# A change to a kernel

A Trainium2 kernel in Tile. Each change is traced through the code before it is run; then its result is given, and at the end why.

## The inputs

From the reference program:

~~~python
kernel_name = 'mk_decoder_postln_d4_seqx_r8_d5ea24'
~~~

The reference program's inputs, by name, type and shape:

~~~text
x: float32 [32, 64, 128]
ctx_1024: float32 [32, 64, 128]
mask_1x1xSxS2_bk0: bool [1, 1, 64, 64]
mask_Bx1x1xS2_ik0: int32 [32, 1, 1, 64]
mask_1x1xSxS2_ik0: int32 [1, 1, 64, 64]
L0_attn_wq: float32 [128, 128]
L0_attn_bq: float32 [128]
L0_attn_wk: float32 [128, 128]
L0_attn_bk: float32 [128]
L0_attn_wv: float32 [128, 128]
L0_attn_bv: float32 [128]
L0_attn_wo: float32 [128, 128]
L0_attn_bo: float32 [128]
L0_xattn_Wq_c: float32 [128, 128]
L0_xattn_bq_c: float32 [128]
L0_xattn_Wk_s: float32 [128, 128]
L0_xattn_bk_s: float32 [128]
L0_xattn_Wv_s: float32 [128, 128]
L0_xattn_bv_s: float32 [128]
L0_xattn_Wq_s: float32 [128, 128]
L0_xattn_bq_s: float32 [128]
L0_xattn_Wk_c: float32 [128, 128]
L0_xattn_bk_c: float32 [128]
L0_xattn_Wv_c: float32 [128, 128]
L0_xattn_bv_c: float32 [128]
L0_xattn_Wg: float32 [128, 256]
L0_xattn_bg: float32 [128]
L0_ffn_wqkv: float32 [2, 128, 1536]
L0_ffn_q_scale: float32 [2, 64]
L0_ffn_k_scale: float32 [2, 64]
L0_ffn_wo: float32 [2, 512, 128]
L0_ffn_ln_g: float32 [2, 128]
L0_ffn_ln_b: float32 [2, 128]
L0_ffn_w1: float32 [2, 128, 682]
L0_ffn_b1: float32 [2, 682]
L0_ffn_w2: float32 [2, 341, 128]
L0_ffn_b2: float32 [2, 128]
L1_attn_wq: float32 [1024, 128]
L1_attn_w_kv_down: float32 [64, 128]
L1_attn_w_k_up: float32 [1024, 64]
L1_attn_w_v_up: float32 [1024, 64]
L1_attn_wo: float32 [128, 1024]
L1_xattn_Wq: float32 [128, 128]
L1_xattn_Wk: float32 [128, 128]
L1_xattn_Wv: float32 [128, 128]
L1_xattn_Wo: float32 [128, 128]
L1_xattn_bo: float32 [128]
L1_ffn_Wr: float32 [8, 128]
L1_ffn_br: float32 [8]
L1_ffn_W1: float32 [8, 512, 128]
L1_ffn_b1: float32 [8, 512]
L1_ffn_W2: float32 [8, 128, 512]
L1_ffn_b2: float32 [8, 128]
L2_attn_Wq: float32 [128, 128]
L2_attn_bq: float32 [128]
L2_attn_Wk: float32 [128, 128]
L2_attn_bk: float32 [128]
L2_attn_Wv: float32 [128, 128]
L2_attn_bv: float32 [128]
L2_attn_Wo: float32 [128, 128]
L2_attn_bo: float32 [128]
L2_xattn_Wq: float32 [128, 128]
L2_xattn_bq: float32 [128]
L2_xattn_Wk: float32 [128, 128]
L2_xattn_bk: float32 [128]
L2_xattn_Wv: float32 [128, 128]
L2_xattn_bv: float32 [128]
L2_xattn_Wo: float32 [128, 128]
L2_xattn_bo: float32 [128]
L2_ffn_gate_w: float32 [128, 8]
L2_ffn_gate_b: float32 [8]
L2_ffn_w1: float32 [8, 128, 512]
L2_ffn_b1: float32 [8, 512]
L2_ffn_w2: float32 [8, 512, 128]
L2_ffn_b2: float32 [8, 128]
L3_attn_Wq: float32 [128, 128]
L3_attn_bq: float32 [128]
L3_attn_Wk: float32 [128, 128]
L3_attn_bk: float32 [128]
L3_attn_Wv: float32 [128, 128]
L3_attn_bv: float32 [128]
L3_attn_Wo: float32 [128, 128]
L3_attn_bo: float32 [128]
L3_attn_token_positions: int32 [256]
L3_xattn_Wq: float32 [128, 128]
L3_xattn_bq: float32 [128]
L3_xattn_Wk: float32 [128, 128]
L3_xattn_bk: float32 [128]
L3_xattn_Wv: float32 [128, 128]
L3_xattn_bv: float32 [128]
L3_ffn_kernel: bfloat16 [128, 128]
L3_ffn_input_scale: float32 [1]
L3_ffn_kernel_scale: float32 [1]
L3_ffn_bias: bfloat16 [128]
~~~

## The kernel

This version passes the check below. Parts that the changes do not touch are left out, as marked.

~~~python
import math
from contextlib import ExitStack
import ml_dtypes
import numpy as np
import concourse.bass as bass
import concourse.tile as tile
from concourse import mybir
from concourse._compat import with_exitstack
F32 = mybir.dt.float32
BF16 = mybir.dt.bfloat16
I32 = mybir.dt.int32
U8 = mybir.dt.uint8
U32 = mybir.dt.uint32
# ... lines 14 to 16 left out
P = 128
B, S, D = 32, 64, 128
NT = B * S
NBLK = 4
TB = NT // NBLK
BPB = B // NBLK
TPB = TB // P
CAP = 80
NEXP = 8
NTT = NT // P
NTL = NTT + NEXP - 1
XR = D + 4
SORTED = NEXP * NT + NEXP * P - P
# ... lines 30 to 34 left out
def _constants():
# ... lines 36 to 53 left out
    pos = np.arange(S, dtype=f)
# ... lines 55 to 59 left out
    for name, th in (("r0", th0), ("r3", th3)):
        th = th.astype(f)[:, (p % 8) // 2].T
        cos, sin = np.cos(th), np.sin(th) * sgn8
        s8 = f(1.0 / math.sqrt(8))
# ... lines 64 to 72 left out
    half = np.arange(0, 64, 2, dtype=f)
    base = (half + f(0.4 * 64)) / f(1.4 * 64)
# ... lines 75 to 94 left out
        self.rows, self.n, self.at, self.pieces = rows, 0, {}, []
# ... lines 96 to 98 left out
        self.at[name] = (self.n, a.shape[1], a.shape[0])
# ... lines 100 to 106 left out
def _packs(i):
# ... lines 108 to 115 left out
    first = ("ident", "ident2", "causal", "head4", "r0")
# ... lines 117 to 120 left out
    def attn8(name, pre, names, rope=False, bias=True, out=True):
        wq, wk, wv, wo = (np.asarray(i[pre + n]) for n in names[:3] + (names[3] if out else names[2],))
        pc = dict(wq=wq.T, wk=wk.T, wv=wv.T)
        if out:
            pc["wo"] = wo.T
        if bias:
            bq, bk, bv = (np.asarray(i[pre + n]) for n in names[4:6] + ("bv",))
            pc.update(bq=col(bq), bk=col(bk), bv=col(bv))
        if rope:
            pc.update(wqs=wq[swap].T, wks=wk[swap].T, bqs=col(bq[swap]), bks=col(bk[swap]))
        pack(name, **pc)
# ... lines 132 to 170 left out
    row = lambda v: np.asarray(v).reshape(1, -1)
# ... lines 172 to 187 left out
    at = {n: pk.at for n, pk in packs.items()}
# ... lines 189 to 214 left out
def bc(ap, axis, n):
    ap = ap.unsqueeze(axis)
    shape = list(ap.shape)
    shape[axis] = n
    return ap.to_broadcast(shape)
# ... lines 220 to 222 left out
    def at(self, step, place, f):
        self.work.setdefault((step, place), []).append(f)
# ... lines 225 to 228 left out
class Decoder:
    def __init__(self, ctx, tc, ins, at, out):
        self.tc, self.nc, self.ins, self.at, self.out = tc, tc.nc, ins, at, out
# ... lines 232 to 239 left out
    def ps8(self, tag, name):
        n = 1024 if tag == "S" else 512
        return self.psum.tile([P, n], F32, tag=tag, name=name, bufs=self.BUFS8[tag])
    def sb(self, shape, tag, bufs, dt=F32):
        return self.work.tile(shape, dt, tag=tag, name=tag, bufs=bufs)
    def q2(self, shape, name, dt=F32):
        return self.work.tile(shape, dt, tag="q2", name=name, bufs=self.NQ[0])
    def q4(self, shape, name, dt=F32):
        return self.work.tile(shape, dt, tag="q4", name=name, bufs=self.NQ[1])
    def const(self, shape, name, dt=F32, bufs=1):
        return self.keep.tile(shape, dt, tag=name, name=name, bufs=bufs)
    def once(self, shape, name, dt=F32):
        return self.sb(shape, name, 1, dt)
    def load(self, tile_, src):
        self.nc.sync.dma_start(tile_, src)
    ROTATING = dict(
# ... lines 256 to 258 left out
    def load_pack(self, name):
        n = self.ins[name].shape[1]
        tag, bufs = self.ROTATING.get(name, ("w_" + name, 1))
# ... lines 262 to 265 left out
        src = self.ins[name]
        if src.shape[0] == 1:
            src = src[0].partition_broadcast(P)
        self.load(t[:, :n], src)
        return {k: t[:r if r > 1 else P, o : o + w] for k, (o, w, r) in self.at[name].items()}
    def mm(self, out, lhsT, rhs, start=True, stop=True):
        self.nc.tensor.matmul(out, lhsT=lhsT, rhs=rhs, start=start, stop=stop)
    def tt(self, out, a, b, op, eng=None):
        (eng or self.nc.vector).tensor_tensor(out=out, in0=a, in1=b, op=op)
    def setup(self):
# ... lines 276 to 278 left out
        self.xt, self.xT, self.xfull = [], [], [None] * NBLK
        w = {}
        w["l0a"] = self.load_pack("l0a")
        for b in range(NBLK):
            xT = self.const([P, TB], "xT", bufs=5)
# ... lines 284 to 305 left out
        self.ident = self.c["ident"]
# ... lines 307 to 309 left out
        nc.vector.tensor_copy(self.identb, self.c["ident"])
        self.causal = self.const([P, 64], "causal", BF16)
        nc.vector.tensor_copy(self.causal, self.c["causal"])
        self.ones = self.const([P, P], "ones")
        nc.gpsimd.memset(self.ones, 1.0)
        self.tokens = self.const([P, NTT], "tokens", I32)
# ... lines 316 to 328 left out
    def clear(self, sp, first):
        self.cleared = []
        zero = {}
        def start():
            z = zero[0] = self.q2([P, 3, XR], "zero")
            self.nc.gpsimd.memset(z, 0.0)
            self.nc.gpsimd.memset(z.bitcast(I32)[:, :, D:], 1 << 16)
        def part(dst, o, n, m, d):
# ... lines 337 to 340 left out
        parts = [(self.sorted_x, i * P * 15, 5, 3, XR) for i in range(9)]
# ... lines 342 to 344 left out
    def rstd(self, var, n):
        nc = self.nc
        r = self.sb([P, TPB], "rstd", 4)
        nc.gpsimd.tensor_scalar(r[:, :n], var, EPS, None, ALU.add)
        self.tt(r[:, :n], r[:, :n], self.nhalf[:, :n], ALU.pow, nc.gpsimd)
        return r
    def layernorm(self, z, last=False):
        nc = self.nc
        st = self.sb([P, TPB, 6], "bnst", 3)
        mv = self.sb([P, TPB, 2], "bnmv", 3)
# ... lines 355 to 366 left out
    def transposed(self, x):
        ps = self.ps("M", "xTps")
        for t in range(TPB):
            self.nc.tensor.transpose(ps[:, t * P : (t + 1) * P], x[:, t, :], self.ident)
        xT = self.const([P, TB], "xT", bufs=5)
        self.nc.scalar.copy(xT, ps)
        return xT
    def residual(self, x, row):
# ... lines 375 to 413 stand in the diff
        got = {}
        def proj(wname, x):
            ps = self.ps8("G", "proj")
            self.mm(ps, w[wname], x)
            return ps
        def turned(wname, bname, x, tab, o):
            ps, ps2 = proj(wname, x), proj(wname + "s", x)
            t1 = self.q2([P, TB], "rot")
            nc.vector.scalar_tensor_tensor(v3(o), v3(ps), w[bname], bc(tab[:, 0:64], 1, BPB), ALU.add, ALU.mult)
# ... lines 423 to 429 stand in the diff
                turned("wq", "bq", self.xT[blk], rope[:, 0:128], qT)
            elif "bq" in w:
                nc.scalar.activation(qT, proj("wq", self.xT[blk]), AF.Identity, bias=bqs, scale=scale)
            else:
                nc.scalar.mul(qT, proj("wq", self.xT[blk]), scale)
        def k_part():
            kT = self.q2([P, TB], "k8")
            if rope is not None:
                turned("wk", "bk", src(blk), rope[:, 128:256], kT)
            elif "bk" in w:
                nc.scalar.activation(kT, proj("wk", src(blk)), AF.Identity, bias=w["bk"], scale=1.0)
            else:
                nc.scalar.copy(kT, proj("wk", src(blk)))
# ... lines 443 to 449 stand in the diff
            p3 = self.ps8("G", "vps").rearrange("p (b h d) -> p b h d", h=8, d=8)
            wv = w["wv"].rearrange("p (h u d) -> p h u d", u=2, d=8)
            for b in range(BPB):
                for u in range(2):
                    self.mm(p3[64 * u : 64 * u + 64, b], x[:, b * S : (b + 1) * S], wv[:, :, u, :])
            v = got["v"] = self.v8[blk % 2]
# ... lines 456 to 462 stand in the diff
        ps = self.ps8("S", "s8")
        kind, m = mask[0], mask[0] and getattr(self, mask[1])
        for h in range(2):
            o = ps[:, h * 512 : (h + 1) * 512]
            o4 = o.rearrange("p (n h k) -> p n h k", n=2, k=S)
            g = 2 * gg + h
            if kind == "all":
                self.mm(o.rearrange("p (h k) -> p h k", k=S), self.identb, bc(m, 1, 8), True, False)
            elif kind == "batch":
# ... lines 472 to 487 left out
        mx = self.sb([P, 16], "mx8", 4)
# ... lines 489 to 493 left out
    def attn8_turn(self, pr):
        flat = pr.rearrange("p h k -> p (h k)")
        out = []
        for h in range(2):
            ps = self.ps8("G", "ptps").rearrange("p (n q) -> p n q", q=P)
            for j in range(4):
                c = (4 * h + j) * P
                self.nc.tensor.transpose(ps[:, j, :], flat[:, c : c + P], self.ident)
            o = self.q2([P, 4, P], "pT")
# ... lines 503 to 510 stand in the diff
            w = setup["w"] = self.w[name]
            setup["row"] = row
            if has_out and "bv" in w:
                ps = self.ps8("G", "bvps")
                self.mm(ps[:, 0:D], w["bv"].to_broadcast([P, P]), w["wo"])
                setup["row"] = self.sb([P, D], "borow", 2)
                self.tt(setup["row"], ps[:, 0:D], row, ALU.add)
            if rope is None and "bq" in w:
                setup["bqs"] = self.sb([P, 1], "bqs", 2)
# ... lines 520 to 526 stand in the diff
            blk, pp = divmod(m, 2)
            prs[n] = self.attn8_scores(blk, pp, gg, prep[blk][0], mask)
        def turn(n):
            pTs[n] = self.attn8_turn(prs.pop(n))
        def values(n):
            m, gg = divmod(n, 2)
            blk, pp = divmod(m, 2)
            if gg == 0:
                os_[m] = self.ps8("G", "o8")
# ... lines 536 to 550 left out
        def normal(m):
# ... lines 552 to 554 left out
            a = self.sb([P, 2, D], "a256", 3)
            self.tt(a.rearrange("p n (h d) -> p n h d", d=8), o3[:, :, :, 0:8], bc(rec, 3, 8), ALU.mult)
            os_[m] = a
        def turn_a(m):
            ps = self.ps8("G", "aT")
            a = os_.pop(m)
            for i in range(2):
                nc.tensor.transpose(ps[:, i * P : (i + 1) * P], a[:, i, :], self.ident)
# ... lines 563 to 572 stand in the diff
                ps = self.ps8("G", "y8")
                aT = os_.pop(m)
                for j in range(2):
# ... lines 576 to 589 stand in the diff
            sp.at(base + n + 2, 5, lambda n=n: values(n))
        for m in range(2 * NBLK):
# ... lines 592 to 597 stand in the diff
        st, cols = [{} for _ in range(NBLK)], {}
        def start():
            w = self.w[name]
            for n, b, f in (("hbg", "bg", 0.5), ("bqc", "bqc", s), ("bqs", "bqs", s)):
                cols[n] = self.once([P, 1], "c_" + n)
                nc.vector.tensor_scalar(cols[n], w[b], f, None, ALU.mult)
        def project(blk):
            w = self.w[name]
            xT, cT = self.xT[blk], self.ctxT[blk]
# ... lines 607 to 614 left out
        def values(blk):
            w = self.w[name]
            xT, cT = self.xT[blk], self.ctxT[blk]
# ... lines 618 to 625 left out
        def score(blk):
# ... lines 627 to 635 left out
            mx = self.sb([P, 8], "mx8", 4)
# ... lines 637 to 640 left out
            sm = self.sb([P, 8], "rec", 3)
# ... lines 642 to 657 left out
        def gate(blk):
# ... lines 659 to 677 left out
        for blk in range(NBLK):
# ... lines 679 to 684 left out
    def rope64(self, ps, cos, sin):
        s = ps.rearrange("p (c h d) -> p c h d", c=2, d=64)
        t1 = self.q4([P, 2, 8, 64], "turn")
# ... lines 688 to 699 left out
    def scores64(self, qT, kT, nh):
        nc = self.nc
        ps = self.ps8("S", "s64")
# ... lines 703 to 713 left out
        mx = self.sb([P, 2, nh], "mx8", 4)
# ... lines 715 to 720 left out
    def normal64(self, p3, nh):
        nc = self.nc
        sm = self.sb([P, 2 * nh], "rec", 3)
# ... lines 724 to 752 left out
    def tiles64(self, sp, first, n, project, twist, turn, nh, wo, done):
        st = {}
        ys = {}
        def start(i):
            st[i] = project(i)
        def rope(i):
# ... lines 759 to 790 left out
    def local_transformer(self, sp, base, names):
        nc = self.nc
        cur, tabs = {}, []
        def tables():
# ... lines 795 to 799 left out
        def shifted(l, blk):
            if l == 0:
                src, cur[l, blk] = self.xT[blk], self.xt[blk]
            else:
                src = self.ps8("G", "hps")
# ... lines 805 to 835 left out
        def twist(i, t):
            ps, rn = t
            tab = tabs[i // 16]
            full = lambda a: a.unsqueeze(2).to_broadcast([P, 2, 8, 64])
            t1 = self.rope64(ps, full(tab[:, :, 0, :]), full(tab[:, :, 1, :]))
# ... lines 841 to 849 left out
        def done(i, y):
# ... lines 851 to 856 left out
        def normed(l, blk):
# ... lines 858 to 863 left out
            st = self.sb([P, TPB, 6], "bnst", 3)
            mv = self.sb([P, TPB, 2], "bnmv", 3)
# ... lines 866 to 895 left out
        def second(l, blk):
            w, hs = self.w[names[l]], ff.pop((l, blk))
            x1 = x1s.pop((l, blk))
            xb = self.residual(x1, self.rows[f"l0f_b2{l}"])
# ... lines 900 to 920 left out
    def latent_attn(self, sp, base, name):
        nc = self.nc
        tab = self.c["r1"].rearrange("p (c s d) -> p c s d", c=2, d=64)
        lats, zs = {}, {}
# ... lines 925 to 929 left out
        def project(i):
            w = self.w[name]
            blk, t = divmod(i, TPB)
            xT, lat = self.xT[blk], lats[blk]
            tok = slice(t * P, (t + 1) * P)
            full = lambda a: a.unsqueeze(1).unsqueeze(1).to_broadcast([P, 2, 8, 64])
# ... lines 936 to 964 left out
        def done(i, y):
            blk, t = divmod(i, TPB)
            if t == 1:
                zs[blk] = self.q2([P, TPB, D], "z")
            r = slice(t - 1, t + 1)
            self.tt(zs[blk][:, r, :], y, self.xt[blk][:, r, :], ALU.add)
            if t == TPB - 1:
                self.norm(blk, zs.pop(blk), pool=False)
        self.tiles64(sp, base, 16, project, lambda i, t: t, turn, 8, lambda i: self.w[name]["wo"], done)
        for blk in range(NBLK):
            sp.at(base + 4 * blk - 1, 7, lambda blk=blk: latent(blk))
# ... lines 976 to 1022 stand in the diff
        ).ins
        for d in done:
            self.tc.declare_no_dep(i, d, reason="rows of different tokens")
        self.after(i, behind)
        done.append(i)
    def after(self, ins, done):
        dep = mybir.DependencyInfo(mybir.DependencyClass.Sync, mybir.DependencyReason.DATA)
        for d in done:
# ... lines 1031 to 1071 stand in the diff
        AHEAD = 3
        def fetch():
            big = self.big.rearrange("p (e n) -> p e n", e=NEXP)
# ... lines 1075 to 1082 stand in the diff
            whole = self.once([P, 8], "whole", I32)
            self.tt(whole, ps[:, 0:8], self.c["less1"], ALU.subtract)
            nc.vector.tensor_scalar(whole, whole, 7, 7, ALU.logical_shift_right, ALU.logical_shift_left)
            size = self.once([P, 8], "size")
            nc.vector.tensor_copy(size, whole)
            ends = [self.once([P, 8], f"ends{i}") for i in range(2)]
            cur = size
            for i, n in enumerate((1, 2, 4)):
# ... lines 1091 to 1101 left out
            rows = self.once([P, NTL], "tile_rows")
# ... lines 1103 to 1107 left out
            for j in range(NTL):
                if j % 3 == 0:
                    xg[j // 3] = self.q2([P, 3, XR], "xsorted")
                row = number(1, j, SORTED - P, mybir.EngineType.SP)
# ... lines 1112 to 1114 left out
        def number(i, j, most, engine):
# ... lines 1116 to 1119 left out
        def weights(j):
# ... lines 1121 to 1127 left out
        def turn(j):
            ps = self.ps8("G", "xsT")
            nc.tensor.transpose(ps[:, 0:P], xg[j // 3][:, j % 3, 0:D], self.ident)
            xT = self.sb([P, P], "xsT", 3)
# ... lines 1132 to 1146 left out
        def second(j):
# ... lines 1148 to 1158 left out
        def tile_(j):
            if j == 0:
                turn(0)
                turn(1)
            if j + 2 < NTL:
                turn(j + 2)
            hidden(j)
            if j:
# ... lines 1167 to 1176 stand in the diff
        self.routed(
# ... lines 1178 to 1191 stand in the diff
        NS = NEXP * CAP
        wts = [self.big[:, e * EROW : (e + 1) * EROW] for e in range(NEXP)]
        def fetch():
            for e, w in enumerate(wts):
# ... lines 1196 to 1208 stand in the diff
                n = min(3, NEXP - g)
                xg[g // 3] = self.q2([P, 3, XR], "chosen")
                self.load_after(xg[g // 3][0:CAP, 0:n, :], v[:, g : g + n, :], k["done"])
        def turn(e):
            ps = self.ps8("G", "xsT")
            nc.tensor.transpose(ps[:, 0:CAP], xg[e // 3][0:CAP, e % 3, 0:D], self.ident[0:CAP, 0:CAP])
            st[e] = self.sb([P, P], "xsT", 3)[:, 0:CAP]
            nc.scalar.copy(st[e], ps[:, 0:CAP])
# ... lines 1217 to 1224 left out
        def second(e):
# ... lines 1226 to 1235 left out
        def tile_(e):
            if e == 0:
                turn(0)
                turn(1)
            if e + 2 < NEXP:
                turn(e + 2)
            hidden(e)
            if e:
# ... lines 1244 to 1253 stand in the diff
                nc.vector.scalar_tensor_tensor(
                    z[b][:, t, :], z[b][:, t, :], k["gate"][:, n : n + 1], self.xt[b][:, t, :], ALU.mult, ALU.add
                )
            self.norm(b, z.pop(b), False if b else "both")
        self.routed(
# ... lines 1259 to 1268 stand in the diff
    def masks(self):
        nc = self.nc
        m8 = self.q2([P, S], "m1_u8", U8)
        for r in range(2):
            self.load(m8[64 * r : 64 * r + 64, :], self.ins["m1"])
        self.mask1 = self.const([P, S], "mask1", BF16)
        nc.vector.tensor_scalar(self.mask1, m8, 0.0, MASKED, ALU.is_equal, ALU.mult)
        s32 = self.q2([P, S], "m3s_i32", I32)
# ... lines 1277 to 1284 left out
        self.mask3 = self.const([P, B // 2, S], "mask3", BF16)
        nc.vector.tensor_scalar(self.mask3, p32, 0.0, MASKED, ALU.is_equal, ALU.mult)
        self.tt(self.mask3, self.mask3, bc(sub, 1, B // 2), ALU.min)
    def high(self, dst, v):
        self.nc.vector.tensor_scalar(dst.bitcast(I32), v.bitcast(I32), -4096, None, ALU.bitwise_and)
    def scale_parts(self, s):
        nc = self.nc
        p = self.sb([P, 4], "sparts", 2)
        nc.vector.reciprocal(p[:, 0:1], s)
        nc.vector.tensor_scalar(p[:, 1:2], p[:, 0:1], -1.0, None, ALU.mult)
# ... lines 1295 to 1325 stand in the diff
            k["sc"] = self.once([P, 1], "fscale")
# ... lines 1327 to 1354 stand in the diff
    k.setup()
    rows = k.rows
    x, c = (lambda b: k.xT[b]), (lambda b: k.ctxT[b])
    s8 = 1.0 / math.sqrt(8)
    late = lambda sp, step, name: sp.at(step, 0, lambda: k.w.update({name: k.load_pack(name)}))
    sp = Steps()
    sp.at(18, 7, k.masks)
    k.clear(sp, 34)
    k.attn8(sp, 0, "l0a", rope=k.c["r0"], row=rows["l0a_bo"], mask=("all", "causal"))
    k.gated_xattn(sp, 14, "l0x")
    late(sp, 14, "l2x")
    n = 14 + 9
    k.local_transformer(sp, n, ("l0f0", "l0f1"))
    late(sp, n + 9, "l0f1")
# ... lines 1369 to 1395 stand in the diff
        tc.manual_schedule(engines={mybir.EngineType.PE}),
    ):
        sp.run()
def kernel(**inputs):
    import concourse.bacc as bacc
    from concourse.bass_utils import run_bass_kernel_spmd
    arrays, at = _host(inputs)
    nc = bacc.Bacc("TRN2", target_bir_lowering=False, num_devices=1)
    ins = {
# ... lines 1405 to 1412 left out
~~~

## The check

Each version is built for the chip and then run in the instruction-level simulator with its race detector on. The run must end, and the outputs must be finite and agree with the reference within bounds. A version can fail by a data race, a semaphore race, a deadlock, NaN or inf, wrong values, a read of memory that it has not written, or a refusal by the build. The simulator fills memory that was never written with NaN and refuses most reads of bytes that still belong to an earlier tile. Tile gives a tile its slot at its first write; tiles of one tag take their slots in the order in which the code first writes them, while other ready work may be reordered; a deadlock over slots is found when the kernel is built.

## Change 1, to the kernel above

~~~diff
--- before.py
+++ after.py
@@ -375,39 +375,46 @@
         r = self.q2([P, TPB, D], "resid")
         self.tt(r, x, bc(row, 1, TPB), ALU.add, self.nc.gpsimd)
         return r
-    def norm(self, blk, z, pool=True, number=False):
-        nc = self.nc
+    def norm(self, blk, z, pool=True, number=False, part=(0, TPB)):
+        nc = self.nc
+        t0, n = part
         st = self.sb([P, TPB, 6], "bnst", 3)
         mv = self.sb([P, TPB, 2], "bnmv", 3)
-        for t in range(TPB):
-            nc.vector.bn_stats(st[:, t, :], z[:, t, :])
+        for t in range(n):
+            nc.vector.bn_stats(st[:, t, :], z[:, t0 + t, :])
             nc.vector.bn_aggr(mv[:, t, :], st[:, t, :])
-        r = self.rstd(mv[:, :, 1], TPB)
-        full = self.const([P, TPB, XR], "x", bufs=5)
-        x = full[:, :, 0:D]
-        if number:
-            nc.gpsimd.tensor_copy(full.bitcast(I32)[:, :, D:], bc(self.tokens[:, blk * TPB : (blk + 1) * TPB], 2, XR - D))
-        half = TPB // 2 if pool == "both" else 0
+        r = self.rstd(mv[:, 0:n, 1], n)
+        if t0 == 0:
+            full = self.xfull[blk] = self.const([P, TPB, XR], "x", bufs=5)
+            self.xt[blk], self.xT[blk] = full[:, :, 0:D], None
+            if number:
+                nc.gpsimd.tensor_copy(
+                    full.bitcast(I32)[:, :, D:], bc(self.tokens[:, blk * TPB : (blk + 1) * TPB], 2, XR - D)
+                )
+        x = self.xt[blk]
+        half = n // 2 if pool == "both" else 0
         if half or pool is None or pool:
             eng = nc.gpsimd if pool and not half else nc.vector
-            for t in range(half, TPB):
+            for t in range(half, n):
                 eng.tensor_scalar(
-                    x[:, t, :], z[:, t, :], mv[:, t, 0:1], r[:, t : t + 1], ALU.subtract, ALU.mult
+                    x[:, t0 + t, :], z[:, t0 + t, :], mv[:, t, 0:1], r[:, t : t + 1], ALU.subtract, ALU.mult
                 )
         if half or pool is False:
             nb = self.sb([P, TPB], "nb", 3)
-            nc.vector.scalar_tensor_tensor(nb, mv[:, :, 0], -1.0, r[:, 0:TPB], ALU.mult, ALU.mult)
-            for t in range(half or TPB):
-                nc.scalar.activation(x[:, t, :], z[:, t, :], AF.Identity, bias=nb[:, t : t + 1], scale=r[:, t : t + 1])
-        self.xt[blk], self.xT[blk], self.xfull[blk] = x, None, full
-    def turn_x(self, blk):
+            nc.vector.scalar_tensor_tensor(nb[:, 0:n], mv[:, 0:n, 0], -1.0, r[:, 0:n], ALU.mult, ALU.mult)
+            for t in range(half or n):
+                nc.scalar.activation(
+                    x[:, t0 + t, :], z[:, t0 + t, :], AF.Identity, bias=nb[:, t : t + 1], scale=r[:, t : t + 1]
+                )
+    def turn_x(self, blk, part=(0, TPB)):
+        t0, n = part
         ps = self.ps8("G", "xTps")
-        for t in range(TPB):
-            self.nc.tensor.transpose(ps[:, t * P : (t + 1) * P], self.xt[blk][:, t, :], self.ident)
-        xT = self.const([P, TB], "xT", bufs=5)
-        self.nc.scalar.copy(xT, ps)
-        self.xT[blk] = xT
-    def attn8_prep(self, blk, w, src, rope, scale, bqs):
+        for t in range(n):
+            self.nc.tensor.transpose(ps[:, t * P : (t + 1) * P], self.xt[blk][:, t0 + t, :], self.ident)
+        if t0 == 0:
+            self.xT[blk] = self.const([P, TB], "xT", bufs=5)
+        self.nc.scalar.copy(self.xT[blk][:, t0 * P : (t0 + n) * P], ps[:, 0 : n * P])
+    def attn8_prep(self, blk, w, src, rope, scale, bqs, quick):
         nc = self.nc
         head = self.c["head4"]
         v3 = lambda t: t.rearrange("p (b s) -> p b s", s=S)
@@ -423,7 +430,7 @@
             nc.vector.scalar_tensor_tensor(
                 v3(t1), v3(ps2), w[bname + "s"], bc(tab[:, 64:128], 1, BPB), ALU.add, ALU.mult
             )
-            self.tt(o, o, t1, ALU.add, nc.gpsimd)
+            self.tt(o, o, t1, ALU.add, nc.vector if quick else nc.gpsimd)
         def q_part():
             qT = got["q"] = self.q2([P, TB], "q8")
             if rope is not None:
@@ -443,7 +450,10 @@
             got["k"] = []
             for i in range(2):
                 kx = self.q4([P, 2, TB], "kx")
-                self.tt(kx, bc(kT, 1, 2), bc(head[:, 2 * i : 2 * i + 2], 2, TB), ALU.mult, nc.gpsimd)
+                eng = nc.vector if quick and i else nc.gpsimd
+                self.wide = eng.tensor_tensor(
+                    out=kx, in0=bc(kT, 1, 2), in1=bc(head[:, 2 * i : 2 * i + 2], 2, TB), op=ALU.mult
+                ).ins
                 got["k"].append(kx)
         def v_part():
             x = src(blk)
@@ -456,7 +466,7 @@
             for u in range(2):
                 r = slice(64 * u, 64 * u + 64)
                 nc.scalar.copy(v[r, :, :, u, 0:8], p3[r])
-        return got, (q_part, k_part, v_part)
+        return got, (k_part, q_part, v_part)
     def attn8_scores(self, blk, pp, gg, prep, mask):
         nc = self.nc
         qT, kx = prep["q"], prep["k"]
@@ -503,8 +513,9 @@
             self.nc.scalar.copy(o, ps)
             out.append(o)
         return out
-    def attn8(self, sp, base, name, src=None, rope=None, scale=1.0, row=None, mask=(None, None), has_out=True, number=False):
-        nc = self.nc
+    def attn8(self, sp, base, name, src=None, rope=None, scale=1.0, row=None, mask=(None, None), has_out=True, split=False, number=False):
+        nc = self.nc
+        quick = src is None
         src = src or (lambda b: self.xT[b])
         setup, prep, prs, pTs, os_, zs, rs = {}, {}, {}, {}, {}, {}, {}
         def start():
@@ -520,7 +531,7 @@
                 nc.vector.tensor_scalar(setup["bqs"], w["bq"], scale, None, ALU.mult)
         def prepare(blk, i):
             if i == 0:
-                prep[blk] = self.attn8_prep(blk, setup["w"], src, rope, scale, setup.get("bqs"))
+                prep[blk] = self.attn8_prep(blk, setup["w"], src, rope, scale, setup.get("bqs"), quick and blk == 0)
             prep[blk][1][i]()
         def score(n):
             m, gg = divmod(n, 2)
@@ -563,10 +574,11 @@
             aT = self.sb([P, 2, P], "aT", 2)
             nc.scalar.copy(aT, ps[:, 0:256].rearrange("p (n q) -> p n q", q=P))
             os_[m] = aT
+        def resid(blk):
+            rs[blk] = self.xt[blk] if setup["row"] is None else self.residual(self.xt[blk], setup["row"])
         def out(m):
             blk, i = divmod(m, 2)
             if i == 0:
-                rs[blk] = self.xt[blk] if setup["row"] is None else self.residual(self.xt[blk], setup["row"])
                 zs[blk] = self.q2([P, TPB, D], "z")
             z, x = (t[:, 2 * i : 2 * i + 2, :] for t in (zs[blk], rs[blk]))
             if has_out:
@@ -576,14 +588,25 @@
                     self.mm(ps[:, j * D : (j + 1) * D], aT[:, j, :], setup["w"]["wo"])
                 self.tt(z, ps[:, 0:256].rearrange("p (t d) -> p t d", d=D), x, ALU.add)
             else:
-                self.tt(z, os_.pop(m), x, ALU.add, nc.gpsimd)
-            if i == 1:
-                self.norm(blk, zs.pop(blk), None if number and blk == NBLK - 1 else True, number)
+                self.tt(z, os_.pop(m), x, ALU.add, nc.vector if halved(blk) else nc.gpsimd)
+        def halved(blk):
+            return split and blk == NBLK - 1
+        def normal_x(m):
+            blk, i = divmod(m, 2)
+            if halved(blk):
+                self.norm(blk, zs[blk], None, number, (2 * i, 2))
+            elif i == 1:
+                self.norm(blk, zs.pop(blk), True, number)
         sp.at(base - 4, 3, start)
         for blk in range(NBLK):
             for i in range(3):
                 sp.at(base + 4 * blk - 4 + i, 4, lambda blk=blk, i=i: prepare(blk, i))
-            sp.at(base + 4 * blk + 8, 6, lambda blk=blk: self.turn_x(blk))
+            sp.at(base + 4 * blk + 2, 5.5, lambda blk=blk: resid(blk))
+            if halved(blk):
+                sp.at(base + 17, 5.5, lambda blk=blk: self.turn_x(blk, (0, 2)))
+                sp.at(base + 20, 6, lambda blk=blk: self.turn_x(blk, (2, 2)))
+            else:
+                sp.at(base + 4 * blk + 8, 6, lambda blk=blk: self.turn_x(blk))
         for n in range(4 * NBLK):
             sp.at(base + n, 0, lambda n=n: score(n))
             sp.at(base + n + 2, 2, lambda n=n: turn(n))
@@ -592,6 +615,7 @@
             if has_out:
                 sp.at(base + 2 * m + 4, 1, lambda m=m: turn_a(m))
             sp.at(base + 2 * m + 4, 3, lambda m=m: out(m))
+            sp.at(base + 2 * m + 4, 3.01 if has_out or halved(m // 2) else 5.5, lambda m=m: normal_x(m))
     def gated_xattn(self, sp, base, name):
         nc = self.nc
         s = 1.0 / math.sqrt(D)
@@ -976,47 +1000,46 @@
             sp.at(base + 4 * blk + 9, 3, lambda blk=blk: self.turn_x(blk))
     def route(self, lg, oh, gate=None):
         nc = self.nc
-        mx = self.sb([P, TPB], "rmx", 4)
+        n = lg.shape[1]
+        mx = self.sb([P, TPB], "rmx", 4)[:, 0:n]
         nc.vector.tensor_reduce(mx, lg, AX.X, ALU.max)
         if gate is not None:
             self.tt(lg, lg, bc(mx, 2, 8), ALU.subtract)
             nc.scalar.activation(lg, lg, AF.Exp)
-            sm = self.sb([P, TPB], "rmx", 4)
+            sm = self.sb([P, TPB], "rmx", 4)[:, 0:n]
             nc.vector.tensor_reduce(sm, lg, AX.X, ALU.add)
             nc.vector.reciprocal(sm, sm)
             self.tt(lg, lg, bc(sm, 2, 8), ALU.mult)
             mx = gate
             nc.vector.tensor_reduce(mx, lg, AX.X, ALU.max)
-        rank = bc(self.c["rank8"], 1, TPB)
+        rank = bc(self.c["rank8"], 1, n)
         self.tt(lg, lg, bc(mx, 2, 8), ALU.is_equal)
         self.tt(lg, lg, rank, ALU.mult)
-        rk = self.sb([P, TPB], "rmx", 4)
+        rk = self.sb([P, TPB], "rmx", 4)[:, 0:n]
         nc.vector.tensor_reduce(rk, lg, AX.X, ALU.max)
         self.tt(oh, rank, bc(rk, 2, 8), ALU.is_equal)
-    def tally(self, st, blk, base):
-        before = st["before"] = self.sb([P, TPB + 1, 8], "before", 3)
+    def tally(self, st, t0, n, base):
+        before = st["before", t0] = self.sb([P, TPB + 1, 8], "before", 3)
         last = st.get("sum", base)
         self.nc.gpsimd.tensor_copy(before[:, 0, :], last)
-        for t in range(TPB):
-            self.tt(before[:, t + 1, :], last, st["oh"][:, blk * TPB + t, :], ALU.add)
+        for t in range(n):
+            self.tt(before[:, t + 1, :], last, st["oh"][:, t0 + t, :], ALU.add)
             last = before[:, t + 1, :]
         st["sum"] = last
-    def rank(self, st, blk):
-        n = TPB * NEXP
-        ps = self.ps8("G", "inc")
-        oh = st["oh"][:, blk * TPB : (blk + 1) * TPB, :]
-        self.mm(ps[:, 0:n], self.c["tri"], oh.rearrange("p t e -> p (t e)"), True, False)
-        self.mm(ps[:, 0:n], self.ones, st["before"][:, 0:TPB, :].rearrange("p t e -> p (t e)"), False, True)
-        return ps[:, 0:n].rearrange("p (t e) -> p t e", e=8)
-    def rows_of(self, st, blk, pos):
-        nc = self.nc
-        oh = st["oh"][:, blk * TPB : (blk + 1) * TPB, :]
-        own = self.sb([P, TPB, 8], "own", 2)
-        self.tt(own, pos, oh, ALU.mult)
-        slot = self.sb([P, TPB], "slot_f", 2)
+    def rank(self, st, t0, n):
+        ps = self.ps8("G", "inc")[:, 0 : n * NEXP]
+        oh = st["oh"][:, t0 : t0 + n, :]
+        self.mm(ps, self.c["tri"], oh.rearrange("p t e -> p (t e)"), True, False)
+        self.mm(ps, self.ones, st["before", t0][:, 0:n, :].rearrange("p t e -> p (t e)"), False, True)
+        return ps.rearrange("p (t e) -> p t e", e=8)
+    def rows_of(self, st, t0, n, pos):
+        nc = self.nc
+        own = self.sb([P, TPB, 8], "own", 2)[:, 0:n, :]
+        self.tt(own, pos, st["oh"][:, t0 : t0 + n, :], ALU.mult)
+        slot = self.sb([P, TPB], "slot_f", 2)[:, 0:n]
         nc.vector.tensor_reduce(slot, own, AX.X, ALU.add)
-        at = st["at", blk] = self.sb([P, TPB], "slot", 3, U32)
-        nc.vector.tensor_copy(at, slot)
+        at = st["at", t0] = self.sb([P, TPB], "slot", 4, U32)
+        nc.vector.tensor_copy(at[:, 0:n], slot)
     def scatter(self, dst, src, at, done, behind, bound):
         i = self.nc.gpsimd.indirect_dma_start(
             dst, bass.IndirectOffsetOnAxis(at, 0), src, None, bounds_check=bound, oob_is_err=False
@@ -1031,41 +1054,46 @@
             self.tc.add_manual_dep(ins, d.name, dep, reason="rows of all tokens")
     def load_after(self, tile_, src, done):
         self.after(self.nc.sync.dma_start(tile_, src).ins, done)
-    def logits(self, st, blk, part, wr, br):
-        if part == 0:
-            st["lg", blk] = self.sb([P, TPB, 8], "lg", 3)
-        ps = self.ps8("G", "rps")[:, 0:16].rearrange("p (t e) -> p t e", e=8)
-        for i in range(2):
-            t = 2 * part + i
-            self.mm(ps[:, i, :], self.xT[blk][:, t * P : (t + 1) * P], wr)
-        self.tt(st["lg", blk][:, 2 * part : 2 * part + 2, :], ps, bc(br, 1, 2), ALU.add)
     def routed(self, sp, st, ready, wr, br, base, rows, dst, bound, gated):
-        def choose(blk):
-            if blk == 0:
+        def logits(t0, i):
+            if i == 0:
+                st["lg", t0] = self.sb([P, TPB, 8], "lg", 3)
+            blk, t = divmod(t0 + i, TPB)
+            ps = self.ps8("G", "rps")[:, 0:16].rearrange("p (t e) -> p t e", e=8)
+            for j in range(2):
+                self.mm(ps[:, j, :], self.xT[blk][:, (t + j) * P : (t + j + 1) * P], wr)
+            self.tt(st["lg", t0][:, i : i + 2, :], ps, bc(br, 1, 2), ALU.add)
+        def choose(t0, n):
+            if t0 == 0:
                 st["oh"] = self.once([P, NTT, 8], "oh_all")
                 st["gate"] = self.once([P, NTT], "gate_all")
-            t = slice(blk * TPB, (blk + 1) * TPB)
-            self.route(st.pop(("lg", blk)), st["oh"][:, t, :], st["gate"][:, t] if gated else None)
-            self.tally(st, blk, self.c[base])
-        def scatter(blk, t):
+            t = slice(t0, t0 + n)
+            self.route(st.pop(("lg", t0))[:, 0:n, :], st["oh"][:, t, :], st["gate"][:, t] if gated else None)
+            self.tally(st, t0, n, self.c[base])
+        def scatter(t0, t):
+            blk, i = divmod(t0 + t, TPB)
             self.scatter(
-                dst, self.xfull[blk][:, t, :], st["at", blk][:, t : t + 1], st["done"], self.cleared, bound
+                dst, self.xfull[blk][:, i, :], st["at", t0][:, t : t + 1], st["done"], self.cleared, bound
             )
-        for b, n in enumerate(ready):
-            if b == NBLK - 1:
-                places = [(n, 7), (n, 7), (n, 7.1), (n, 8)] + [(n, 8)] * 4
-            else:
-                places = [(n + 1, 1.5), (n + 1, 4.5), (n + 1, 5.5), (n + 2, 4.5)]
-                places += [(n + 2, 4.6)] * 4 if b == NBLK - 2 else [(n + 3 + t // 2, 2 + t % 2 * 3) for t in range(4)]
-            for i in range(2):
-                sp.at(*places[i], lambda b=b, i=i: self.logits(st, b, i, wr, br))
-            sp.at(*places[2], lambda b=b: choose(b))
-            sp.at(*places[3], lambda b=b: rows(b))
-            for t in range(TPB):
-                sp.at(*places[4 + t], lambda b=b, t=t: scatter(b, t))
+        n = ready
+        pieces = [
+            (0, 4, (n + 1, 1.5), (n + 1, 4.5), (n + 1, 5.6), (n + 3, 1.5), [(n + 3 + t // 2, 2.5 + t % 2 * 3) for t in range(4)]),
+            (4, 4, (n + 5, 1.5), (n + 5, 4.5), (n + 5, 5.6), (n + 7, 1.5), [(n + 7 + t // 2, 2.5 + t % 2 * 3) for t in range(4)]),
+            (8, 4, (n + 9, 1.5), (n + 9, 4.5), (n + 9, 5.6), (n + 10, 3.3), [(n + 10, 3.4)] * 4),
+            (12, 2, (n + 10, 0.5), None, (n + 10, 0.6), (n + 10, 3.6), [(n + 10, 3.7)] * 2),
+            (14, 2, (n + 12, 7), None, (n + 12, 7.1), (n + 12, 8), [(n + 12, 8)] * 2),
+        ]
+        for t0, m, first, second, chosen, ranked, scattered in pieces:
+            sp.at(*first, lambda t0=t0: logits(t0, 0))
+            if second:
+                sp.at(*second, lambda t0=t0: logits(t0, 2))
+            sp.at(*chosen, lambda t0=t0, m=m: choose(t0, m))
+            sp.at(*ranked, lambda t0=t0, m=m: rows(t0, m))
+            for t, at in enumerate(scattered):
+                sp.at(*at, lambda t0=t0, t=t: scatter(t0, t))
     def token_rows(self, i, b):
         return self.token_y[i][b * TB : (b + 1) * TB, :].rearrange("(t p) d -> p t d", p=P)
-    def sorted_experts(self, sp, name, ready, fetched, tiles, back):
+    def sorted_experts(self, sp, name, ready, fetched, tiles, back, later):
         nc = self.nc
         k = dict(done=[], y=[])
         wts, xg, st, ys, z = {}, {}, {}, {}, {}
@@ -1075,8 +1103,8 @@
             src = self.ins["l1f_w"].rearrange("(e p) n -> p e n", p=P)
             for e in range(0, NEXP, 2):
                 self.load(big[:, e : e + 2, :], src[:, e : e + 2, :])
-        def rows(blk):
-            self.rows_of(k, blk, self.rank(k, blk))
+        def rows(t0, n):
+            self.rows_of(k, t0, n, self.rank(k, t0, n))
         def tables():
             ps = self.ps8("G", "cnt")
             self.mm(ps[:, 0:8], self.ones, k["sum"])
@@ -1167,10 +1195,9 @@
                 second(j - 1)
             if j == NTL - 1:
                 second(j)
-        def rows_back():
-            for b in range(NBLK):
-                z[b] = self.q2([P, TPB, D], "z")
-                self.load_after(z[b], self.token_rows(0, b), k["y"])
+        def rows_back(b):
+            z[b] = self.q2([P, TPB, D], "z")
+            self.load_after(z[b], self.token_rows(0, b), k["y"] + ([self.wide] if b else []))
         def added(b):
             self.tt(z[b], z[b], self.xt[b], ALU.add)
             self.norm(b, z.pop(b), False if b else "both")
@@ -1178,14 +1205,16 @@
             sp, k, ready, self.w[name]["wr"], self.rows["l1f_br"], "base1", rows, self.sorted_x, None, False
         )
         sp.at(*fetched, fetch)
-        sp.at(ready[3], 8.1, tables)
+        sp.at(ready + 12, 8.1, tables)
         for j, at in enumerate(tiles):
             sp.at(*at, lambda j=j: tile_(j))
-        sp.at(tiles[-1][0], tiles[-1][1] + 0.05, rows_back)
+        sp.at(tiles[-1][0], tiles[-1][1] + 0.05, lambda: rows_back(0))
+        for b in range(1, NBLK):
+            sp.at(*later, lambda b=b: rows_back(b))
         for b in range(NBLK):
             sp.at(*back[b], lambda b=b: added(b))
             sp.at(back[b][0], back[b][1] + 0.1, lambda b=b: self.turn_x(b))
-    def capacity_experts(self, sp, name, ready, fetched, tiles, back):
+    def capacity_experts(self, sp, name, ready, fetched, tiles, back, later):
         nc = self.nc
         k = dict(done=[], y=[])
         xg, st, ys, z = {}, {}, {}, {}
@@ -1196,13 +1225,13 @@
                 self.load(w[:, 0 : 4 * P], self.ins[name + "_w1"][e])
                 self.load(w[:, 4 * P : 8 * P].rearrange("p (c d) -> p c d", d=P), self.ins[name + "_w2"][e])
                 self.load(w[0:CAP, 8 * P : 8 * P + D], self.ins[name + "_b2"][0, e * D : (e + 1) * D].partition_broadcast(CAP))
-        def rows(blk):
-            ps = self.rank(k, blk)
-            over = self.sb([P, TPB, 8], "over", 2)
-            self.tt(over, ps, bc(self.c["last2"], 1, TPB), ALU.is_gt)
-            pos = self.sb([P, TPB, 8], "pos", 2)
+        def rows(t0, n):
+            ps = self.rank(k, t0, n)
+            over = self.sb([P, TPB, 8], "over", 2)[:, 0:n, :]
+            self.tt(over, ps, bc(self.c["last2"], 1, n), ALU.is_gt)
+            pos = self.sb([P, TPB, 8], "pos", 2)[:, 0:n, :]
             nc.vector.scalar_tensor_tensor(pos, over, 65536.0, ps, ALU.mult, ALU.add)
-            self.rows_of(k, blk, pos)
+            self.rows_of(k, t0, n, pos)
         def loads():
             v = self.chosen_x.rearrange("(e p) d -> p e d", p=CAP)
             for g in range(0, NEXP, 3):
@@ -1244,10 +1273,9 @@
                 second(e - 1)
             if e == NEXP - 1:
                 second(e)
-        def rows_back():
-            for b in range(NBLK):
-                z[b] = self.q2([P, TPB, D], "z")
-                self.load_after(z[b], self.token_rows(1, b), k["y"])
+        def rows_back(b):
+            z[b] = self.q2([P, TPB, D], "z")
+            self.load_after(z[b], self.token_rows(1, b), k["y"] + ([self.wide] if b else []))
         def added(b):
             for t in range(TPB):
                 n = b * TPB + t
@@ -1259,10 +1287,12 @@
             sp, k, ready, self.w[name]["wr"], self.rows["l2f_br"], "base2", rows, self.chosen_x, NS - 1, True
         )
         sp.at(*fetched, fetch)
-        sp.at(ready[3], 8.1, loads)
+        sp.at(ready + 12, 8.1, loads)
         for e, at in enumerate(tiles):
             sp.at(*at, lambda e=e: tile_(e))
-        sp.at(tiles[-1][0], tiles[-1][1] + 0.05, rows_back)
+        sp.at(tiles[-1][0], tiles[-1][1] + 0.05, lambda: rows_back(0))
+        for b in range(1, NBLK):
+            sp.at(*later, lambda b=b: rows_back(b))
         for b in range(NBLK):
             sp.at(*back[b], lambda b=b: added(b))
             sp.at(back[b][0], back[b][1] + 0.1, lambda b=b: self.turn_x(b))
@@ -1295,31 +1325,32 @@
         self.high(p[:, 2:3], s)
         self.tt(p[:, 3:4], s, p[:, 2:3], ALU.subtract)
         return p
-    def quotient(self, x, p, n):
-        nc = self.nc
-        h = self.q2([P, n], "qh")
-        e = self.q2([P, n], "qe")
-        nc.scalar.mul(h, x, p[:, 0:1])
-        self.high(h, h)
-        nc.vector.scalar_tensor_tensor(e, h, p[:, 2:3], x, ALU.mult, ALU.subtract)
-        nc.vector.scalar_tensor_tensor(e, h, p[:, 3:4], e, ALU.mult, ALU.add)
-        nc.vector.scalar_tensor_tensor(e, e, p[:, 1:2], h, ALU.mult, ALU.add)
-        return e
-    def to_e4m3fn(self, dst, v, n):
-        nc = self.nc
-        m = self.q2([P, n], "em")
-        nc.vector.tensor_scalar(m.bitcast(I32), v.bitcast(I32), 0x7F800000, None, ALU.bitwise_and)
-        nc.vector.tensor_scalar(m, m, 2.0**-6, 1.5 * 2.0**20, ALU.max, ALU.mult)
-        self.tt(v, v, m, ALU.add)
-        self.tt(v, v, m, ALU.subtract)
-        nc.vector.tensor_scalar(m, v, 7.3e35, 0.0, ALU.mult, ALU.mult)
-        self.tt(dst, v, m, ALU.add)
-    def fp8_linear(self, sp, base):
-        nc = self.nc
-        k, xq = {}, {}
+    def rounding(self, dst, x, p, n):
+        nc = self.nc
+        h, e, m = (self.q2([P, n], name) for name in ("qh", "qe", "em"))
+        def start():
+            nc.scalar.mul(h, x, p[:, 0:1])
+            self.high(h, h)
+        def remainder():
+            nc.vector.scalar_tensor_tensor(e, h, p[:, 2:3], x, ALU.mult, ALU.subtract)
+            nc.vector.scalar_tensor_tensor(e, h, p[:, 3:4], e, ALU.mult, ALU.add)
+        def quotient():
+            nc.vector.scalar_tensor_tensor(e, e, p[:, 1:2], h, ALU.mult, ALU.add)
+            nc.vector.tensor_scalar(m.bitcast(I32), e.bitcast(I32), 0x7F800000, None, ALU.bitwise_and)
+            nc.vector.tensor_scalar(m, m, 2.0**-6, 1.5 * 2.0**20, ALU.max, ALU.mult)
+        def rounded():
+            self.tt(e, e, m, ALU.add)
+            self.tt(e, e, m, ALU.subtract)
+        def checked():
+            nc.vector.tensor_scalar(m, e, 7.3e35, 0.0, ALU.mult, ALU.mult)
+            self.tt(dst, e, m, ALU.add)
+        return start, remainder, quotient, rounded, checked
+    def fp8_linear(self, sp, base, prepared):
+        nc = self.nc
+        k, parts, xq, zs = {}, {}, {}, {}
         o = self.out.rearrange("(t p) d -> p t d", p=P)
         def weights():
-            kin = self.once([P, D], "kin", BF16)
+            kin = self.q2([P, D], "kin", BF16)
             self.load(kin, self.ins["l3f_k"])
             k["bias"] = self.once([P, D], "fbias", BF16)
             self.load(k["bias"], self.ins["l3f_b"][0].partition_broadcast(P))
@@ -1327,28 +1358,64 @@
             self.tt(k["sc"], self.rows["s_in"], self.rows["s_k"], ALU.mult)
             k["in"] = self.scale_parts(self.rows["s_in"])
             k["q"] = self.once([P, D], "kq", BF16)
-            self.to_e4m3fn(k["q"], self.quotient(kin, self.scale_parts(self.rows["s_k"]), D), D)
-        def rounded(blk):
-            xb = self.q2([P, TB], "xb", BF16)
-            nc.scalar.copy(xb, self.xT[blk])
-            q = xq[blk] = self.q2([P, TB], "xq", BF16)
-            self.to_e4m3fn(q, self.quotient(xb, k["in"], TB), TB)
-        def product(blk):
-            y = self.ps8("G", "y2")
-            q = xq.pop(blk)
-            for t in range(TPB):
-                self.mm(y[:, t * P : (t + 1) * P], q[:, t * P : (t + 1) * P], k["q"])
-            yb = self.q2([P, TPB, D], "yb", BF16)
+            for f in self.rounding(k["q"], kin, self.scale_parts(self.rows["s_k"]), D):
+                f()
+        def start(t0, n):
+            blk, t = divmod(t0, TPB)
+            xb = self.q2([P, TB], "xb", BF16)[:, 0 : n * P]
+            nc.scalar.copy(xb, self.xT[blk][:, t * P : (t + n) * P])
+            xq[t0] = self.q2([P, TB], "xq", BF16)[:, 0 : n * P]
+            parts[t0] = list(self.rounding(xq[t0], xb, k["in"], n * P))
+        def step(t0):
+            parts[t0].pop(0)()
+        def product(t0, n):
+            blk, t = divmod(t0, TPB)
+            y = self.ps8("G", "y2")[:, 0 : n * P]
+            q = xq.pop(t0)
+            for i in range(n):
+                self.mm(y[:, i * P : (i + 1) * P], q[:, i * P : (i + 1) * P], k["q"])
+            yb = self.q2([P, TPB, D], "yb", BF16)[:, 0:n, :]
             nc.scalar.mul(yb, y.rearrange("p (t d) -> p t d", d=D), k["sc"])
-            self.tt(yb, yb, bc(k["bias"], 1, TPB), ALU.add)
-            z = self.q2([P, TPB, D], "z")
-            self.tt(z, yb, self.xt[blk], ALU.add)
-            self.norm(blk, z, None)
-            nc.sync.dma_start(o[:, blk * TPB : (blk + 1) * TPB, :], self.xt[blk])
-        sp.at(base - 8, 6, weights)
-        for blk in range(NBLK):
-            sp.at(base + 4 * blk, 7, lambda blk=blk: rounded(blk))
-            sp.at(base + 4 * blk + 1, 7, lambda blk=blk: product(blk))
+            self.tt(yb, yb, bc(k["bias"], 1, n), ALU.add)
+            if t == 0:
+                zs[blk] = self.q2([P, TPB, D], "z")
+            self.tt(
+                zs[blk][:, t : t + n, :], yb, self.xt[blk][:, t : t + n, :], ALU.add, nc.gpsimd if n == TPB else nc.vector
+            )
+        def ended(t0, n):
+            blk, t = divmod(t0, TPB)
+            x = self.q2([P, TPB, D], "last")[:, 0:n, :]
+            self.last_norm(x, zs[blk][:, t : t + n, :], n, n < TPB)
+            nc.sync.dma_start(o[:, t0 : t0 + n, :], x)
+        sp.at(*prepared, weights)
+        pieces = []
+        for b in range(NBLK - 1):
+            s = base + 4 * b
+            pieces.append((4 * b, 4, [(s, 1.5), (s, 1.6), (s, 5.2), (s + 1, 2.2), (s + 1, 5.2), (s + 2, 2.2), (s + 2, 4.5), (s + 3, 2.2)]))
+        s = base + 9
+        pieces.append((12, 2, [(s, 3.6 + 0.01 * i) for i in range(8)]))
+        pieces.append((14, 2, [(s + 2, 7 + 0.01 * i) for i in range(8)]))
+        for t0, n, at in pieces:
+            fs = [lambda t0=t0, n=n: start(t0, n)] + [lambda t0=t0: step(t0)] * 5
+            fs += [lambda t0=t0, n=n: product(t0, n), lambda t0=t0, n=n: ended(t0, n)]
+            for place, f in zip(at, fs):
+                sp.at(*place, f)
+    def last_norm(self, x, z, n, quick):
+        nc = self.nc
+        st = self.sb([P, TPB, 6], "bnst", 3)
+        mv = self.sb([P, TPB, 2], "bnmv", 3)
+        for t in range(n):
+            nc.vector.bn_stats(st[:, t, :], z[:, t, :])
+            nc.vector.bn_aggr(mv[:, t, :], st[:, t, :])
+        r = self.rstd(mv[:, 0:n, 1], n)
+        if quick:
+            for t in range(n):
+                nc.vector.tensor_scalar(x[:, t, :], z[:, t, :], mv[:, t, 0:1], r[:, t : t + 1], ALU.subtract, ALU.mult)
+            return
+        nb = self.sb([P, TPB], "nb", 3)
+        nc.vector.scalar_tensor_tensor(nb[:, 0:n], mv[:, 0:n, 0], -1.0, r[:, 0:n], ALU.mult, ALU.mult)
+        for t in range(n):
+            nc.scalar.activation(x[:, t, :], z[:, t, :], AF.Identity, bias=nb[:, t : t + 1], scale=r[:, t : t + 1])
 @with_exitstack
 def decoder_kernel(ctx: ExitStack, tc: tile.TileContext, ins, at, out):
     k = Decoder(ctx, tc, ins, at, out)
@@ -1369,27 +1436,25 @@
     k.latent_attn(sp, n + 32, "l1a")
     late(sp, n + 28, "l1a")
     n = n + 48
-    k.attn8(sp, n, "l1x", c, scale=s8, row=rows["l1x_bo"], mask=("all", "mask1"), number=True)
-    ready = [n + 8 + 4 * b for b in range(NBLK)]
-    n = n + 21
+    k.attn8(sp, n, "l1x", c, scale=s8, row=rows["l1x_bo"], mask=("all", "mask1"), split=True, number=True)
+    ready, n = n + 8, n + 21
     tiles = [(n, 0.1 + 0.1 * j) for j in range(NTL)]
     n = n + 4
-    back = [(n - 4, 3.5), (n, 2), (n + 2, 6), (n + 4, 6)]
-    k.sorted_experts(sp, "l1f", ready, (n - 16, 7), tiles, back)
+    back, later = [(n - 4, 3.5), (n, 2), (n + 2, 6), (n + 4, 6)], (n - 1, 2)
+    k.sorted_experts(sp, "l1f", ready, (n - 16, 7), tiles, back, later)
     k.attn8(sp, n, "l2a", scale=s8, row=rows["l2a_bo"], mask=("heads", "alibi"))
-    k.attn8(sp, n + 16, "l2x", c, scale=s8, row=rows["l2x_bo"], number=True)
+    k.attn8(sp, n + 16, "l2x", c, scale=s8, row=rows["l2x_bo"], split=True, number=True)
     late(sp, n + 12, "l3a")
     late(sp, n + 28, "l3x")
     n = n + 16
-    ready = [n + 8 + 4 * b for b in range(NBLK)]
-    n = n + 21
+    ready, n = n + 8, n + 21
     tiles = [(n, 0.1 + 0.1 * j) for j in range(NEXP)]
     n = n + 4
-    back = [(n - 4, 3.5), (n, 2), (n + 2, 6), (n + 4, 6)]
-    k.capacity_experts(sp, "l2f", ready, (n - 14, 7), tiles, back)
+    back, later = [(n - 4, 3.5), (n, 2), (n + 2, 6), (n + 4, 6)], (n - 1, 2)
+    k.capacity_experts(sp, "l2f", ready, (n - 14, 7), tiles, back, later)
     k.attn8(sp, n, "l3a", rope=k.c["r3"], row=rows["l3a_bo"], mask=("all", "causal"))
-    k.attn8(sp, n + 16, "l3x", c, scale=s8, row=rows["l3x_bv"], mask=("batch", "mask3"), has_out=False)
-    k.fp8_linear(sp, n + 16 + 9)
+    k.attn8(sp, n + 16, "l3x", c, scale=s8, row=rows["l3x_bv"], mask=("batch", "mask3"), has_out=False, split=True)
+    k.fp8_linear(sp, n + 16 + 9, (n - 4, 1.5))
     with (
         tc.tile_pool(name="work", bufs=1) as k.work,
         tc.tile_pool(name="psum", bufs=1, space=bass.MemoryType.PSUM) as k.psum,
~~~

### Trace

1. The diff in order.
- `norm` gains `part=(t0, n)`. The "x" tile is taken only when `t0 == 0`, and `xt`/`xfull` are set before the writes.
- `turn_x` gains the same part and writes `ps[:, 0 : n * P]`, then a slice of one "xT".
- `attn8_prep`: DVE may replace Pool (`quick`), `self.wide` is recorded, and k now comes before q.
- `attn8`: `resid` moves earlier, `normal_x` is split from `out`, and the last block may be halved.
- `tally`, `rank` and `rows_of` take `(t0, n)`; `route` takes n from `lg.shape[1]`. "slot" goes from 3 to 4 buffers.
- `routed`: five pieces replace four blocks.
- `rows_back` goes per block, with b>0 at `later` and a dependency on `self.wide`.
- fp8: the rounding is cut into stages, the end goes to q2 "last", weights move to `(n - 4, 1.5)`, and "kin" becomes q2.

2. `norm` with part (2,2): who assigned `self.xt[3]`? `normal_x(6)` is at base+16, 3.01 with (0,2) and takes `full`. `normal_x(7)` is at base+18, 3.01 with (2,2) and writes x[:,2], x[:,3]. Statistics use mv[:,0:2] and r[:,0:2], both written with n=2. The tokens columns are filled for all four t in the first half. Every row of 132 columns is therefore written before it is scattered.

3. Does the second half add the normalised x instead of the old one? `resid(3)` runs at base+14, 5.5, before base+16, and stores `rs[3]`. `out(7)` reads `rs[3][:, 2:4]`. The three split calls pass a `row`, so the tile is a fresh "resid". For the general order, `resid(0)` is at base+2, 5.5 and `out(0)` at base+4, 3. After experts, `added(b)` at n-4, n, n+2 and n+4 precedes `resid(b)` at n+2, n+6, n+10 and n+14. The old value is held where it is needed.

4. `self.xT[3]` is None from base+16 until base+17, 5.5. The q projection for block 3 is now part 1, at base+4·3-4+1 = base+9, and the split attentions take k and v from `c`. No read of None remains. `turn_x(3,(0,2))` writes columns 0–255 and `turn_x(3,(2,2))`, at base+20, 6, writes 256–511. The first half-bank copy reads `ps[:, 0:256]`, just what two transposes wrote.

5. Order of the routed pieces, with ready = base+8. Piece 0: logits at base+9, 1.5 after `turn_x(0)` at base+8, 6; choose at base+9, 5.6; rows at base+11; scatters at base+11 and base+12. Piece 8: logits at base+17, 1.5 and 4.5 after the turn at base+16, 6; choose at 5.6. Piece 12: logits at base+18, 0.5 read xT[3] columns 0–255, written at base+17, 5.5; choose is at 0.6. Its tally starts from `st["sum"]` left by piece 8. Piece 14: base+20, 7 after the turn at base+20, 6. The running sum thus goes 0, 4, 8, 12, 14 without a swap.

6. Can "before" (3 buffers) lock or be overwritten? Piece 8's tile is read by the rank matmul at base+18, 3.3, while piece 12's was written at base+18, 0.6: two live. The next is at base+20. `before[:, 0:n, :]` with n=2 reads slots 0 and 1, both written by the copy and the first addition; slot 2 is the last sum. "slot" has four buffers for five pieces; piece 0's scatters are long before piece 14's conversion at base+20, 8. There is room for each.

7. Shapes for n=2: `ps` is 16 columns, `oh` rearranges to 16, `own` is [128,2,8], and `at[:, 0:2]` is written and then read one column at a time. `divmod(14 + 1, 4)` gives block 3, row 3. In `route`, lg is [128,2,8], and `gate[:, t]` has two columns. The DVE product in `rows_of` has one PSUM operand, `pos`; `is_gt` in capacity also has one. The Trainium skill's PSUM page allows one PSUM tensor input per VectorE instruction. The operands are legal.

8. Are all scatters in `done` before the sorted rows are loaded? Piece 14 scatters at base+20, 8; `tables`/`loads` stand at ready+12 = base+20, 8.1, so all 16 scatters are in the list. The loads use `load_after(..., k["done"])`.

9. `self.wide`: at `later` = (n-1, 2), which instruction is it? The next attention's `prepare(0,0)` at n-4, 4 runs `k_part`, setting it to the i=1 DVE product. Block 1's k part comes at n, 4. Block 0's load at n-4 has no such dependency, so no cycle: wide needs block 0's xT, not z[1..3]. `added(1)` at (n, 2) follows the load at n-1. Does delaying the load lose data safety? `k["y"]` is still in the dependency list.

10. fp8 stages: `fs` has 1+5+2 = 8 entries, and each place list has 8. Block 0 starts at base+9 (l3x base), 1.5, after the turn at base+8, 6. Piece 12 at base+18, 3.6 follows the half turn at base+17. Piece 14 at base+20, 7 follows 20, 6. `zs[3]` is made by piece 12 (t=0) and its upper half filled by piece 14; each `ended` reads only its own half. The arithmetic matches the removed `quotient` and `to_e4m3fn`: e is divided, m masked from e, added and subtracted, and NaN-propagated. xq is first written in `checked`, and read in `product`.

11. Weights at (n-4, 1.5): "sparts" has two buffers, one for `k["in"]` and one for the kernel scale, so neither is displaced. "kin" is consumed inside the same function, in the loop `for f in self.rounding(...)`.

12. Does q2 run out? Live around the next attention: z[2], z[3], one resid, q8 for two blocks and a few pT. z[1..3] are now taken three steps later than before, which lowers pressure; `resid` is held about one and a half steps longer. In fp8, xb, h, e and m die in turn, within a few steps, and xq lives only to `product`. `NQ` stands in left-out lines, so the total cannot be formed.

13. PE order is manual, so is a G tile stuck? Each G tile is written by PE and evacuated by DVE/ACT work that is listed in the same function. The halved logits, rank and turns depend only on earlier entries. "x" and "xT" have 5 buffers: the old block 3 tiles were last read at base+14 (resid) and base+9 (q), before the new ones at base+16 and base+17.

14. Weighing: no printed line leaves an unwritten read, a changed value or a missing wait. The riskiest new access is piece 14's scatter of the half-normalised `xfull[3]`, closed by `normal_x(7)` at base+18 and the token copy at `t0 == 0`. The remaining doubt is q2 slot pressure, whose count is unseen. The forecast is that the version passes, with a slot deadlock as the next possibility.

Verdict before the run: it passes the check (chance of passing: 80 in 100).

### Result

The version passed the check. It also gave the right result on a Trainium2 chip.

## Why change 1 passed

A near version read memory that it had not written, or went out of bounds:

~~~text
RuntimeError: Attempt to read data for sbuf tensor before_9776 (id: 1224) accessed memory that's potentially conflicting with
  - before_9133 (line 244, id: 1147)
~~~

From that version to this one:

~~~diff
--- before.py
+++ after.py
@@ -1020,5 +1020,5 @@
         self.tt(oh, rank, bc(rk, 2, 8), ALU.is_equal)
     def tally(self, st, t0, n, base):
-        before = st["before"] = self.sb([P, TPB + 1, 8], "before", 3)
+        before = st["before", t0] = self.sb([P, TPB + 1, 8], "before", 3)
         last = st.get("sum", base)
         self.nc.gpsimd.tensor_copy(before[:, 0, :], last)
@@ -1031,5 +1031,5 @@
         oh = st["oh"][:, t0 : t0 + n, :]
         self.mm(ps, self.c["tri"], oh.rearrange("p t e -> p (t e)"), True, False)
-        self.mm(ps, self.ones, st["before"][:, 0:n, :].rearrange("p t e -> p (t e)"), False, True)
+        self.mm(ps, self.ones, st["before", t0][:, 0:n, :].rearrange("p t e -> p (t e)"), False, True)
         return ps.rearrange("p (t e) -> p t e", e=8)
     def rows_of(self, st, t0, n, pos):
~~~

The risky place is the overlap of two routed pieces. With `n = ready`, piece 8 (four tiles) is tallied at `(n + 9, 5.6)`. Its rank waits until `(n + 10, 3.3)`. Piece 12 (two tiles) is tallied between them, at `(n + 10, 0.6)`. Piece 8's matmul must still find its own prefix tile, and `before = st["before", t0]` with `st["before", t0][:, 0:n, :]` does that.

With the single key `st["before"]`, piece 12 replaces the entry. Piece 8's rank then reads rows 0 to 3 of piece 12's tile. `tally` with n = 2 wrote only rows 0, 1 and 2 there (one copy, two additions), so row 3 was never written under that tile. "before" has three buffers and piece 12 makes the fourth tile, so its slot likely was piece 0's. That fits the message: a read of `before_9776` meets `before_9133`. The message names the two tiles, not the pieces; that assignment is inferred.

The deciding rule is the checker's: bytes that a tile has not written still belong to the earlier one. Rows 0 to 2 would also have held the wrong piece's counts; not run. The passing version is also right on the chip.

The trace in hindsight. Step 6 came closest: it saw piece 8's tile read at base+18, 3.3 after piece 12's was written at 0.6, and counted "two live" against three buffers. It settled the slots but never asked which tile the name reaches, so the line `st["before", t0]` goes unquoted, and step 14 picked piece 14's scatter as the riskiest access instead.

Step 13 is false: "evacuated by DVE/ACT work that is listed in the same function". `rank` returns its "G" tile, which `rows_of` or `rows` reads, and `proj` and `o8` are also read elsewhere. Steps 12 and 13 rested on left-out `NQ` and `BUFS8`; the pass settles the slot-deadlock doubt.

To carry over. When pieces of a pipeline are re-timed so that one piece's producer runs between another's producer and consumer, check that each dictionary entry passed between them that the producer in between would replace is keyed per piece, and that the reader's extent matches what that piece wrote.
